# A change to a kernel

A Trainium2 kernel in raw Bass. Each change is traced through the code before it is run; then its result is given, and at the end why.

## The inputs

The reference program's inputs, by name, type and shape:

~~~text
L0_attn_x: float32 [4, 1024, 256]
L0_attn_w_qkv: float32 [768, 256]
L0_attn_b_qkv: float32 [768]
L0_attn_w_out: float32 [256, 256]
L0_attn_b_out: float32 [256]
L0_ffn_topk_idx: int32 [2, 128, 4]
L0_ffn_topk_weight: float32 [2, 128, 4]
L0_ffn_gate_weight: float32 [16, 176, 256]
L0_ffn_up_weight: float32 [16, 176, 256]
L0_ffn_down_weight: float32 [16, 256, 176]
L1_attn_w_qkv: float32 [256, 768]
L1_attn_b_qkv: float32 [768]
L1_attn_w_proj: float32 [256, 256]
L1_attn_b_proj: float32 [256]
L1_ffn_weight: float32 [256, 256]
L1_ffn_bias: float32 [256]
~~~

## The kernel

This version passes the check below. Parts that the changes do not touch are left out, as marked.

~~~python
from contextlib import ExitStack
import numpy as np
import concourse.bass as bass
from concourse import mybir
F32 = mybir.dt.float32
BF16 = mybir.dt.bfloat16
I32 = mybir.dt.int32
ALU = mybir.AluOpType
ACT = mybir.ActivationFunctionType
AX_X = mybir.AxisListType.X
P = 128
B, S, D = 4, 1024, 256
NH, HD = 16, 16
DC = D // P
NT = B * S // P
TB = S // P
NG = 4
GH = NH // NG
VW = P // GH
C = 512
NE, FI, TOPK = 16, 176, 4
FC = FI // 2
MT_TILES = 2
EPS = 1e-5
MASKED = -1e30
OFFSET = 16.0
PARTS = 3
QK_ROWS = 6 * HD
POS_ROWS = 12
MAX_ROWS = PARTS
K_MAX = QK_ROWS + POS_ROWS
K_EXP = K_MAX + MAX_ROWS
Q_RUNS = [(0, 0, 3), (3, 0, 2), (5, 0, 1)]
K_RUNS = [(0, 0), (1, 0), (2, 0), (3, 1), (4, 1), (5, 2)]
LOADS = len(Q_RUNS) + len(K_RUNS) + 3
SLOTS = 4
LEAD = 11
GROUPS = B * NG
DEPTH = 3
PROBS = 4
FREE = 1
def maximum_units():
    units = []
    for cls in (0, 1):
        for n in range(1, 5):
            per = 4 // n if n < 3 else 1
            for h in range(0, GH, per):
                units.append((cls, list(range(h, h + per)), 4 * cls + n - 1, cls * C, n * P))
    for qb in range(4, 8):
        for h in range(GH):
            units.append((2, [h], qb, 0, C))
    return units
MAX_UNITS = maximum_units()
BLOCKS = [(kb, qc) for kb in range(TB) for qc in range(kb * P // C, S // C)]
DIAGONAL = [BLOCKS.index((kb, kb * P // C)) for kb in range(TB)]
ORDER = ("EEEMMEEMEMEEMEMEVEEEMMEEMEMEMEMEEMVEEEMMEMVEEEMMEMVEEEMMEMV"
         "EEEMMEMVEEEMMEMMVEEEMMEMVEEEMVEMMMVMMVMMV")
def attention_steps():
    ahead = []
    for g in range(GROUPS + 2):
        units = [("M", g, i) for i in range(len(MAX_UNITS))]
        ahead += units[:3] + [("T", g - 1)] + units[3:] + [("F", g)]
    per_group = len(MAX_UNITS) + 2
    assert ORDER.count("M") == per_group
    def real(steps):
        return [s for s in steps if 0 <= s[1] < GROUPS]
    at = per_group + LEAD
    before, groups = real(ahead[:at]), []
    for g in range(GROUPS):
        own = {"E": iter([("E", g, n, h) for n in range(len(BLOCKS)) for h in range(GH)]),
               "V": iter([("V", g, n) for n in range(len(BLOCKS))]),
               "M": iter(ahead[at:at + per_group])}
        at += per_group
        steps = []
        for kind in ORDER:
            steps.append(next(own[kind]))
            if kind == "V" and BLOCKS[steps[-1][2]] in ((3, 0), (7, 1)):
                steps.append(("O", g, BLOCKS[steps[-1][2]][1]))
        assert all(next(i, None) is None for i in own.values())
        groups.append(real(steps))
    return before, groups
def relative(groups, it):
    return [(s[0], s[1] - NG * it, *s[2:]) for group in groups[NG * it:NG * (it + 1)] for s in group]
BEFORE, STEPS = attention_steps()
BODY = relative(STEPS, 0)
LAST = relative(STEPS, B - 1)
assert BODY == relative(STEPS, 1) == relative(STEPS, B - 2)
def banks(steps):
    return sum(s[0] in "MT" for s in steps)
def sandwich(nc, io, out):
    with ExitStack() as ctx:
        def sb(name, shape, dt=F32):
            return ctx.enter_context(nc.sbuf_tensor(name, shape, dt))
        in_use = []
        def sem(name):
            in_use.append(nc.alloc_semaphore(name))
            return in_use[-1]
        def stage_ends():
            nc.clear_and_free_semaphores(in_use)
            nc.all_engine_barrier()
            in_use.clear()
        q_dram = nc.dram_tensor("q_parts", [B, NG, PARTS, HD, GH, S], BF16).ap()
        k_dram = nc.dram_tensor("k_parts", [B, NG, PARTS, HD, GH, S], BF16).ap()
        v_dram = nc.dram_tensor("values", [B, NG, P, TB, P], F32).ap()
        o_dram = nc.dram_tensor("heads", [B, NG, P, S], F32).ap()
        i_dram = nc.dram_tensor("inverses", [B * NH, S], F32).ap()
        x = sb("x", [P, NT, D])
        w_qkv = sb("w_qkv", [P, 2, DC, 3 * D])
        b_qk = sb("b_qk", [P, 2, 4])
        b_v = sb("b_v", [P, 2, D])
        w_out = sb("w_out", [P, 2, DC, D])
        b_out = sb("b_out", [P, 2, D])
        ident = sb("ident", [P, P])
        ident_b = sb("ident_b", [P, P], BF16)
        mask_max = sb("mask_max", [P, P], BF16)
        eps = sb("eps", [P, 1])
        stats = sb("stats", [P, 2, 4, 6])
        moments = sb("moments", [P, 2, 4, 2])
        rstd = sb("rstd", [P, 2, 4])
        shift = sb("shift", [P, 2, 4])
        norm = sb("norm", [P, 2, 4, D])
        normT = sb("normT", [P, 2, DC * C])
# ... lines 123 to 154 stand in the diff
                q_dram=q_dram, k_dram=k_dram, v_dram=v_dram, o_dram=o_dram, pos_q=io["pos_q"], pos_k=io["pos_k"]))
            stage_ends()
            project_out(nc, sem, layer, dict(
                x=x, w_out=w_out, b_out=b_out, eps=eps, stats=stats, moments=moments, rstd=rstd, shift=shift, norm=norm, big=big, o_dram=o_dram, i_dram=i_dram))
            stage_ends()
            if layer == 0:
                experts(nc, sem, io, dict(
                    x=x, ident=ident, eps=eps, stats=stats, moments=moments, rstd=rstd, shift=shift, norm=norm, normT=normT,
                    big=big, ring=ring, accs=accs))
                stage_ends()
        linear(nc, sem, io, out, dict(
            x=x, ident=ident, eps=eps, stats=stats, moments=moments, rstd=rstd, shift=shift, norm=norm, normT=normT,
            big=big, ring=ring))
def project_qkv(nc, sem, layer, t):
    x, norm, normT = t["x"], t["norm"], t["normT"]
    stats, moments, rstd = t["stats"], t["moments"], t["rstd"]
    big, ring, accs = t["big"], t["ring"], t["accs"]
    scale = (0.25, 0.0625)[layer]
    n = f"p{layer}_"
    stats_done = sem(n + "stats_done")
    stats_seen = sem(n + "stats_seen")
    moments_done = sem(n + "moments_done")
    std_done = sem(n + "std_done")
    rstd_done = sem(n + "rstd_done")
    norm_done = sem(n + "norm_done")
    transposed = sem(n + "transposed")
    normT_done = sem(n + "normT_done")
    qk_made = sem(n + "qk_made")
    qk_left = sem(n + "qk_left")
    rest_done = sem(n + "rest_done")
    mid_done = sem(n + "mid_done")
    low_done = sem(n + "low_done")
    v_made = sem(n + "v_made")
    v_left = sem(n + "v_left")
# ... lines 189 to 194 stand in the diff
          nc.Block() as block):
# ... lines 196 to 201 stand in the diff
            sp.sem_inc(stored[1], FREE)
            with sp.Fori(0, B) as b:
                for u in range(2):
                    k = 2 * b + u
                    for m in range(4):
                        sp.wait_ge(low_done, FREE + 4 * k + m + 1)
                        dram = (t["q_dram"], t["k_dram"])[m // 2]
                        for g in range(2):
                            dst = dram[bass.ds(b, 1), 2 * (m % 2) + g, :, :, :, u * C:(u + 1) * C]
                            sp.dma_start(dst.rearrange("b part r j t -> (b r j) part t"),
                                         parts[64 * g:64 * g + 64, u, m]).then_inc(stored[u], 16)
                    sp.wait_ge(v_left, FREE + 4 * k + 4)
                    for g in range(NG):
                        dst = t["v_dram"][bass.ds(b, 1), g, :, 4 * u:4 * u + 4, :]
                        sp.dma_start(dst.rearrange("b p s c -> (b p) s c"),
# ... lines 217 to 328 stand in the diff
    with ExitStack() as ctx:
        def sb(name, shape, dt=F32):
            return ctx.enter_context(nc.sbuf_tensor(n + name, shape, dt))
        qT = sb("qT", [P, SLOTS, GH, S], BF16)
        kT = sb("kT", [P, SLOTS, GH, S], BF16)
        val = sb("val", [P, SLOTS, TB, P])
        prob = sb("prob", [P, PROBS, GH, C])
        tops = sb("tops", [P, SLOTS, 3, 4, GH])
        rest = sb("rest", [P, SLOTS, 2 * 4 * GH])
        topp = sb("topp", [P, SLOTS, PARTS, GH, 8], BF16)
        topT = sb("topT", [PARTS * GH * 8, SLOTS, P], BF16)
        heads = sb("heads", [P, 2, C])
        arrived = [sem(n + f"arrived{i}") for i in range(SLOTS)]
        toprows = [sem(n + f"toprows{i}") for i in range(SLOTS)]
        ring_made = sem(n + "ring_made")
        ring_free = sem(n + "ring_free")
        scores_made = sem(n + "scores_made")
        scores_free = sem(n + "scores_free")
        prob_used = sem(n + "prob_used")
        heads_left = sem(n + "heads_left")
        top_merged = sem(n + "top_merged")
        top_high = sem(n + "top_high")
        top_rest = sem(n + "top_rest")
        top_mid = sem(n + "top_mid")
        top_low = sem(n + "top_low")
        stored = [sem(n + f"stored{i}") for i in range(2)]
        def loop(eng, run):
            run(BEFORE, 0, 0)
            with eng.Fori(0, B - 1) as it:
                run(BODY, it, banks(BEFORE))
            run(LAST, B - 1, banks(BEFORE))
# ... lines 360 to 364 left out
        with nc.Block() as block:
            @block.sync
            def _(sp):
                def load(it, g):
                    s, more = where(g)
                    b = bass.ds(it + more, 1)
                    for block0, part, count in Q_RUNS:
                        sp.dma_start(qT[block0 * HD:(block0 + count) * HD, s],
                                     t["q_dram"][b, s, part:part + count].rearrange("b a r j t -> (b a r) j t"))\
                            .then_inc(arrived[s], 16)
                    for block0, part in K_RUNS:
                        sp.dma_start(kT[block0 * HD:(block0 + 1) * HD, s],
                                     t["k_dram"][b, s, part].rearrange("b r j t -> (b r) j t"))\
                            .then_inc(arrived[s], 16)
                    sp.dma_start(qT[QK_ROWS:K_MAX, s], t["pos_q"][layer, s]).then_inc(arrived[s], 16)
                    sp.dma_start(kT[QK_ROWS:K_EXP, s], t["pos_k"][layer, s]).then_inc(arrived[s], 16)
                    sp.dma_start(val[:, s], t["v_dram"][b, s].rearrange("b p k c -> (b p) k c"))\
                        .then_inc(arrived[s], 16)
                def run(steps, it, first):
                    r = 0
                    for step in steps:
                        g = step[1]
                        s, more = where(g)
# ... lines 388 to 396 left out
                        if step[0] == "O":
                            qc = step[2]
                            sp.wait_ge(heads_left, 2 + 2 * (NG * it + g) + qc + 1)
                            dst = t["o_dram"][bass.ds(it, 1), g, :, qc * C:(qc + 1) * C]
                            sp.dma_start(dst.rearrange("b r t -> (b r) t"), heads[:, qc, :])\
                                .then_inc(stored[qc], 16)
# ... lines 403 to 405 left out
                for i in range(SLOTS):
                    sp.sem_inc(toprows[i], FREE)
                for qc in range(2):
                    sp.sem_inc(stored[qc], FREE)
# ... lines 410 to 412 left out
                for qc in range(2):
                    sp.wait_ge(stored[qc], FREE + 16 * GROUPS)
            @block.tensor
            def _(pe):
                pe.sem_inc(prob_used, PROBS)
                def run(steps, it, first):
                    r = 0
                    for step in steps:
                        g = step[1]
                        s, more = where(g)
# ... lines 423 to 427 left out
                        if step[0] == "M":
                            cls, hs, qb, k0, keys = MAX_UNITS[step[2]]
                            if step[2] == 0:
                                pe.wait_ge(arrived[s], 16 * LOADS * (it + more + 1))
                            pe.wait_ge(ring_free, made + 1)
                            for i, h in enumerate(hs):
                                cols = ring[:, bank, i * keys:(i + 1) * keys]
                                last = nc.tensor.matmul(cols, qT[0:K_MAX, s, h, qb * P:(qb + 1) * P],
                                                        kT[0:K_MAX, s, h, k0:k0 + keys],
                                                        start=i == 0, stop=cls == 2, skip_group_check=True)
                                if cls < 2:
                                    last = nc.tensor.matmul(cols[:, keys - P:keys], t["ident_b"][:], t["mask_max"][:],
                                                            start=False, stop=True, skip_group_check=True)
                            last.then_inc(ring_made, 1)
                        if step[0] == "T":
                            pe.wait_ge(top_low, G + 1)
                            pe.wait_ge(ring_free, made + 1)
                            nc.tensor.transpose(ring[:, bank, 0:P // 2].bitcast(BF16)[0:PARTS * GH * 8, :],
                                                topp[:, s].rearrange("p a h q -> p (a h q)"), t["ident_b"][:])\
                                .then_inc(ring_made, 1)
                        if step[0] == "E":
# ... lines 449 to 452 left out
                            if n == 0 and h == 0:
                                pe.wait_ge(toprows[s], FREE + 16 * PARTS * (it + more + 1))
                            pe.wait_ge(scores_free, e + 1)
                            q0, q1 = max(kb * P, qc * C), (qc + 1) * C
                            last = nc.tensor.matmul(scores[:, slot, 0:q1 - q0],
# ... lines 458 to 460 left out
                            last.then_inc(scores_made, 1)
                        if step[0] == "V":
# ... lines 463 to 465 left out
                            if n in DIAGONAL:
                                pe.wait_ge(causal, TB * G + DIAGONAL.index(n) + 1)
# ... lines 468 to 471 left out
                            q0, q1 = max(kb * P, qc * C), (qc + 1) * C
                            for h in range(GH):
                                last = nc.tensor.matmul(accs[h * VW:(h + 1) * VW, qc, q0 - qc * C:C],
                                                        val[:, s, kb, h * VW:(h + 1) * VW],
# ... lines 476 to 478 left out
                            last.then_inc(prob_used, 1)
                loop(pe, run)
            @block.scalar
            def _(act):
                act.sem_inc(scores_free, DEPTH)
                act.sem_inc(heads_left, 2)
                def run(steps, it, _):
                    for step in steps:
                        G = NG * it + step[1]
                        if step[0] == "E":
# ... lines 489 to 492 left out
                            width = (qc + 1) * C - max(kb * P, qc * C)
# ... lines 494 to 498 left out
                        if step[0] == "O":
                            qc = step[2]
                            act.wait_ge(prob_used, PROBS + n_blocks * G + BLOCKS.index((4 * qc + 3, qc)) + 1)
                            act.wait_ge(stored[qc], FREE + 16 * G)
                            nc.scalar.copy(heads[:, qc, :], accs[:, qc, :]).then_inc(heads_left, 1)
                loop(act, run)
            @block.vector
            def _(dve):
                dve.sem_inc(ring_free, DEPTH)
                def run(steps, it, first):
                    r = 0
                    for step in steps:
                        g = step[1]
                        s, more = where(g)
# ... lines 513 to 518 left out
                        if step[0] == "M":
                            cls, hs, qb, _, keys = MAX_UNITS[step[2]]
                            nc.vector.reduce_max(
                                tops[:, s, cls, qb % 4, hs[0]:hs[-1] + 1],
                                ring[:, bank, 0:len(hs) * keys].rearrange("p (h k) -> p h k", k=keys),
                                axis=AX_X).then_inc(ring_free, 1)
                        if step[0] == "F":
# ... lines 526 to 533 left out
                            nc.vector.tensor_scalar(part(0), top, OFFSET, -1.0, ALU.add, ALU.mult)\
                                .then_inc(top_high, 1)
                            dve.wait_ge(top_high, G + 1)
                            nc.vector.scalar_tensor_tensor(left, top, OFFSET, part(0), ALU.add, ALU.add)\
                                .then_inc(top_rest, 1)
                            dve.wait_ge(top_rest, G + 1)
                            nc.vector.tensor_scalar(part(1), left, -1.0, None, ALU.mult).then_inc(top_mid, 1)
                            dve.wait_ge(top_mid, G + 1)
                            nc.vector.scalar_tensor_tensor(part(2), left, -1.0, part(1), ALU.mult, ALU.subtract)\
                                .then_inc(top_low, 1)
                        if step[0] == "T":
                            dve.wait_ge(toprows[s], FREE + 16 * PARTS * (it + more))
                            nc.vector.tensor_copy(topT[:, s, :],
                                                  ring[:, bank, 0:P // 2].bitcast(BF16)[0:PARTS * GH * 8, :])\
# ... lines 548 to 550 left out
            def _(pool):
                def run(steps, it, _):
                    for step in steps:
                        if step[0] == "E" and step[2] in DIAGONAL and step[3] == GH - 1:
                            G, n = NG * it + step[1], step[2]
                            pool.wait_ge(scores_free, DEPTH + GH * (n_blocks * G + n + 1))
                            pool.sem_inc(exps_seen, 1)
# ... lines 558 to 562 left out
def project_out(nc, sem, layer, t):
    x, y = t["x"], t["norm"]
    stats, moments, rstd, shift, big = t["stats"], t["moments"], t["rstd"], t["shift"], t["big"]
    n = f"o{layer}_"
# ... lines 567 to 570 left out
    scaled = sem(n + "scaled")
    y_made = sem(n + "y_made")
    y_left = sem(n + "y_left")
    stats_done = sem(n + "stats_done")
    stats_seen = sem(n + "stats_seen")
    moments_done = sem(n + "moments_done")
    std_done = sem(n + "std_done")
    rstd_done = sem(n + "rstd_done")
# ... lines 579 to 581 left out
    with (nc.sbuf_tensor(n + "heads_in", [P, 2, DC, C], F32) as heads_in,
          nc.sbuf_tensor(n + "inverse", [P, 2, DC, C], F32) as inverse,
          nc.sbuf_tensor(n + "denominators", [P, C], F32) as den, nc.Block() as block):
        rows = t["o_dram"].rearrange("b g (j r) t -> (b g j) r t", r=VW)
        halves = t["i_dram"].rearrange("h (u t) -> (h u) t", u=2)
        @block.sync
        def _(sp):
            sp.dma_start(den[:], rows[:, HD, :].rearrange("h (u t) -> h u t", u=2)).then_inc(den_loaded, 16)
# ... lines 590 to 592 left out
            with sp.Fori(0, B) as b:
                for u in range(2):
                    sp.wait_ge(y_made, FREE + 4 * b)
                    for c in range(DC):
                        heads = bass.ds(NH * b + c * NH // 2, NH // 2)
                        sp.dma_start(heads_in[:, u, c], rows[heads, 0:HD, u * C:(u + 1) * C])\
                            .then_inc(arrived[u], 16)
                        src = t["i_dram"][heads, u * C:(u + 1) * C].rearrange("h (o t) -> h o t", o=1)
                        sp.dma_start(inverse[:, u, c], src.to_broadcast([NH // 2, HD, C])).then_inc(arrived[u], 16)
        @block.gpsimd
        def _(pool):
            with pool.Fori(0, B) as b:
                for u in range(2):
                    pool.wait_ge(arrived[u], 16 * 2 * DC * (b + 1))
                    nc.gpsimd.tensor_tensor(heads_in[:, u], heads_in[:, u], inverse[:, u], ALU.mult)\
                        .then_inc(scaled, 1)
        @block.tensor
        def _(pe):
            pe.sem_inc(y_made, FREE)
            with pe.Fori(0, B) as b:
                for u in range(2):
                    pe.wait_ge(scaled, 2 * b + u + 1)
                    pe.wait_ge(y_left, FREE + 4 * b)
                    for s in range(4):
                        for c in range(DC):
                            last = nc.tensor.matmul(big[:, u, s * D:(s + 1) * D],
                                                    heads_in[:, u, c, s * P:(s + 1) * P], t["w_out"][:, layer, c, :],
                                                    start=c == 0, stop=c == DC - 1)
                        if s % 2:
                            last.then_inc(y_made, 1)
        @block.vector
        def _(dve):
            dve.sem_inc(y_left, FREE)
            dve.sem_inc(x_done, FREE)
            dve.wait_ge(den_loaded, 16)
            nc.vector.reciprocal(den[:], den[:]).then_inc(den_inverted, 1)
            with dve.Fori(0, B) as b:
                for u in range(2):
                    k = 2 * b + u
                    for half in range(2):
# ... lines 633 to 635 left out
                        nc.vector.tensor_tensor(
                            y[:, u, 2 * half:2 * half + 2, :],
                            big[:, u, half * C:(half + 1) * C].rearrange("p (s d) -> p s d", d=D),
                            t["b_out"][:, layer:layer + 1, :].to_broadcast([P, 2, D]), ALU.add).then_inc(y_left, 1)
                    dve.wait_ge(y_left, FREE + 2 * k + 2)
                    for s in range(4):
                        nc.vector.bn_stats(stats[:, u, s, :], y[:, u, s, :]).then_inc(stats_done, 1)
                    dve.wait_ge(stats_done, 4 * k + 4)
                    dve.sem_inc(stats_seen, 1)
                    for s in range(4):
                        nc.vector.bn_aggr(moments[:, u, s, :], stats[:, u, s, :]).then_inc(moments_done, 1)
                for u in range(2):
                    k = 2 * b + u
                    dve.wait_ge(std_done, k + 1)
                    nc.vector.reciprocal(rstd[:, u, :], rstd[:, u, :]).then_inc(rstd_done, 1)
                    dve.wait_ge(rstd_done, k + 1)
                    nc.vector.scalar_tensor_tensor(shift[:, u, :], moments[:, u, :, 0], -1.0, rstd[:, u, :],
                                                   ALU.mult, ALU.mult).then_inc(shift_done, 1)
                for u in range(2):
                    k = 2 * b + u
                    for s in range(4):
                        dve.wait_ge(y_done, 4 * k + s + 1)
                        here = x[:, bass.ds(8 * b + 4 * u + s, 1), :]
                        nc.vector.tensor_tensor(here, here, y[:, u, s:s + 1, :], ALU.add).then_inc(x_done, 1)
        @block.scalar
        def _(act):
            with act.Fori(0, B) as b:
                for u in range(2):
                    act.wait_ge(moments_done, 4 * (2 * b + u) + 4)
                    nc.scalar.activation(rstd[:, u, :], moments[:, u, :, 1], ACT.Sqrt, bias=t["eps"][:, 0:1])\
                        .then_inc(std_done, 1)
                for u in range(2):
                    k = 2 * b + u
                    act.wait_ge(shift_done, k + 1)
                    for s in range(4):
                        nc.scalar.activation(y[:, u, s, :], y[:, u, s, :], ACT.Identity,
                                             bias=shift[:, u, s:s + 1], scale=rstd[:, u, s:s + 1])\
                            .then_inc(y_done, 1)
def experts(nc, sem, io, t):
    x, norm, normT, big, ring, accs = t["x"], t["norm"], t["normT"], t["big"], t["ring"], t["accs"]
    stats, moments, rstd, shift = t["stats"], t["moments"], t["rstd"], t["shift"]
    nt = MT_TILES
    with ExitStack() as ctx:
# ... lines 679 to 695 left out
        moments_done = sem("e_moments_done")
        std_done = sem("e_std_done")
        share_done = sem("e_share_done")
        norm_done = sem("e_norm_done")
        transposed = sem("e_transposed")
        normT_done = sem("e_normT_done")
# ... lines 702 to 709 left out
        with nc.Block() as block:
            @block.sync
            def _(sp):
                sp.dma_start(idx[:], io["topk_idx"].rearrange("(n p) k -> p n k", p=P)).then_inc(routing, 16)
                sp.dma_start(chosen_w[:], io["topk_weight"].rearrange("(n p) k -> p n k", p=P)).then_inc(routing, 16)
                sp.dma_start(expert_no[:], io["expert_no"]).then_inc(routing, 16)
# ... lines 716 to 724 left out
            def _(dve):
                dve.sem_inc(act_done, FREE)
                dve.sem_inc(actT_done, FREE)
# ... lines 728 to 735 left out
                dve.sem_inc(moments_done, 1)
                dve.wait_ge(std_done, 1)
                link(nc.vector.reciprocal(rstd[:, 0, 0:nt], rstd[:, 0, 0:nt]))
                for s in range(nt):
                    nc.vector.tensor_scalar(norm[:, 0, s, :], x[:, s, :], moments[:, 0, s, 0:1], rstd[:, 0, s:s + 1],
                                            ALU.subtract, ALU.mult).then_inc(norm_done, 1)
# ... lines 742 to 752 left out
                dve.sem_inc(share_done, 1)
                dve.wait_ge(transposed, 1)
                nc.vector.tensor_copy(normT[:, 0, 0:DC * nt * P], big[:, 0, 0:DC * nt * P]).then_inc(normT_done, 1)
                with dve.Fori(0, NE // 2) as i:
                    for e in range(2):
                        dve.wait_ge(gate_done, nt * (2 * i + e) + nt)
                        dve.wait_ge(act_transposed, FREE + 2 * i)
                        for s in range(nt):
                            nc.vector.scalar_tensor_tensor(
                                act_in[:, e, s, :], gated[:, e, s, :], share[:, s, 0, bass.ds(2 * i + e, 1)],
                                big[:, e, s * C + FI:s * C + 2 * FI], ALU.mult, ALU.mult).then_inc(act_done, 1)
                    for e in range(2):
                        dve.wait_ge(act_transposed, FREE + 2 * i + e + 1)
                        dve.wait_ge(down_done, FREE + 2 * i)
                        nc.vector.tensor_copy(act_inT[:, e].rearrange("p c t -> p (c t)"),
                                              ring[0:FC, e, :]).then_inc(actT_done, 1)
# ... lines 769 to 773 left out
                dve.sem_inc(moments_done, 1)
                dve.wait_ge(std_done, 2)
# ... lines 776 to 781 left out
            def _(act):
                def root(n):
                    act.wait_ge(moments_done, n)
                    nc.scalar.activation(rstd[:, 0, 0:nt], moments[:, 0, 0:nt, 1], ACT.Sqrt, bias=t["eps"][:, 0:1])\
                        .then_inc(std_done, 1)
# ... lines 787 to 796 left out
            def _(pe):
                pe.sem_inc(down_done, FREE)
                pe.sem_inc(act_transposed, FREE)
                pe.wait_ge(norm_done, nt)
                for s in range(nt):
                    for c in range(DC):
                        last = nc.tensor.transpose(big[:, 0, (c * nt + s) * P:(c * nt + s + 1) * P],
                                                   norm[:, 0, s, c * P:(c + 1) * P], t["ident"][:])
                last.then_inc(transposed, 1)
                pe.wait_ge(normT_done, 1)
# ... lines 807 to 809 left out
                with pe.Fori(0, NE // 2) as i:
                    for e in range(2):
                        pe.wait_ge(w_arrived[e], 32 * (i + 1))
                        pe.wait_ge(act_done, FREE + nt * 2 * i)
                        for s in range(nt):
                            for c in range(DC):
                                last = nc.tensor.matmul(big[:, e, s * C:s * C + 2 * FI],
                                                        normT[:, 0, (c * nt + s) * P:(c * nt + s + 1) * P],
                                                        w_in[:, e, c, :], start=c == 0, stop=c == DC - 1)
                            last.then_inc(in_made, 1)
                    for e in range(2):
                        pe.wait_ge(act_done, FREE + nt * (2 * i + e) + nt)
                        pe.wait_ge(actT_done, FREE + 2 * i)
                        for c in range(2):
                            for s in range(nt):
                                last = nc.tensor.transpose(ring[0:FC, e, (c * nt + s) * P:(c * nt + s + 1) * P],
                                                           act_in[:, e, s, c * FC:(c + 1) * FC], t["ident"][:])
                        last.then_inc(act_transposed, 1)
                    for e in range(2):
                        pe.wait_ge(actT_done, FREE + 2 * i + e + 1)
                        for s in range(nt):
                            for c in range(2):
                                last = nc.tensor.matmul(accs[:, 0, s * D:(s + 1) * D],
                                                        act_inT[:, e, c, s * P:(s + 1) * P], w_down[:, e, c, :],
                                                        start=False, stop=True, skip_group_check=True)
                        last.then_inc(down_done, 1)
def linear(nc, sem, io, out, t):
    x, norm, normT, big, ring = t["x"], t["norm"], t["normT"], t["big"], t["ring"]
    stats, moments, rstd, shift = t["stats"], t["moments"], t["rstd"], t["shift"]
    with ExitStack() as ctx:
# ... lines 840 to 846 left out
        bias = sb("bias", [P, 1, D])
# ... lines 848 to 851 left out
        loaded = sem("l_loaded")
# ... lines 853 to 857 left out
        stats_done = sem("l_stats_done")
        stats_seen = sem("l_stats_seen")
        moments_done = sem("l_moments_done")
        std_done = sem("l_std_done")
        rstd_done = sem("l_rstd_done")
        norm_done = sem("l_norm_done")
        transposed = sem("l_transposed")
        normT_done = sem("l_normT_done")
# ... lines 866 to 876 left out
        with nc.Block() as block:
            @block.sync
            def _(sp):
                sp.dma_start(w[:], io["w_ffn"].rearrange("(c p) i -> p c i", p=P)).then_inc(loaded, 16)
                sp.dma_start(bias[:, 0, :], io["b_ffn"]).then_inc(loaded, 16)
                with sp.Fori(0, B) as b:
                    for u in range(2):
                        sp.wait_ge(x_done, FREE + 8 * b + 4 * u + 4)
                        dst = out[bass.ds(b, 1), u * C:(u + 1) * C, :]
                        sp.dma_start(dst.rearrange("b (s p) d -> p (b s) d", p=P),
                                     x[:, bass.ds(8 * b + 4 * u, 4), :]).then_inc(written, 16)
                sp.wait_ge(written, 16 * 2 * B)
            @block.scalar
            def _(act):
                act.wait_ge(loaded, 32)
# ... lines 892 to 894 left out
                with act.Fori(0, B) as b:
                    for u in range(2):
                        act.wait_ge(moments_done, 4 * (2 * b + u) + 4)
                        nc.scalar.activation(rstd[:, u, :], moments[:, u, :, 1], ACT.Sqrt, bias=t["eps"][:, 0:1])\
                            .then_inc(std_done, 1)
                    for u in range(2):
                        act.wait_ge(transposed, FREE + 2 * b + u + 1)
                        act.wait_ge(y_made, FREE + 4 * b)
                        nc.scalar.copy(normT[:, u, :], big[:, u, :]).then_inc(normT_done, 1)
# ... lines 904 to 907 left out
                    for u in range(2):
                        k = 2 * b + u
                        act.wait_ge(shift_done, k + 1)
                        for s in range(4):
                            nc.scalar.activation(y[:, u, s, :], y[:, u, s, :], ACT.Identity,
                                                 bias=shift[:, u, s:s + 1], scale=rstdy[:, u, s:s + 1])\
                                .then_inc(y_done, 1)
            @block.vector
            def _(dve):
                dve.sem_inc(norm_done, FREE)
# ... lines 918 to 987 left out
            def _(pe):
# ... lines 989 to 991 left out
                for co in range(DC):
                    for ci in range(DC):
                        last = nc.tensor.transpose(ring[:, 0, ci * D + co * P:ci * D + (co + 1) * P],
# ... lines 995 to 997 left out
                with pe.Fori(0, B) as b:
                    for u in range(2):
# ... lines 1000 to 1002 left out
                        for s in range(4):
                            for c in range(DC):
                                last = nc.tensor.transpose(big[:, u, c * C + s * P:c * C + (s + 1) * P],
                                                           norm[:, u, s, c * P:(c + 1) * P], t["ident"][:])
                        last.then_inc(transposed, 1)
                    for u in range(2):
                        k = 2 * b + u
                        pe.wait_ge(normT_done, k + 1)
                        for s in range(4):
                            for c in range(DC):
                                last = nc.tensor.matmul(big[:, u, s * D:(s + 1) * D],
# ... lines 1014 to 1052 left out
    w_qkv = np.stack([a["L0_attn_w_qkv"].T, a["L1_attn_w_qkv"]])[:, :, order]
    b_qkv = np.stack([a["L0_attn_b_qkv"], a["L1_attn_b_qkv"]])
    w_out = np.stack([a["L0_attn_w_out"].T, a["L1_attn_w_proj"]])
# ... lines 1056 to 1077 left out
    io = {name: nc.dram_tensor(f"in_{name}", v.shape, mybir.dt.from_np(v.dtype), kind="ExternalInput").ap()
          for name, v in arrays.items()}
# ... lines 1080 to 1083 left out
~~~

## The check

Each version is built for the chip and then run in the instruction-level simulator with its race detector on. The run must end, and the outputs must be finite and agree with the reference within bounds. A version can fail by a data race, a semaphore race, a deadlock, NaN or inf, wrong values, a read of memory that it has not written, or a refusal by the build. The simulator fills memory that was never written with NaN and refuses most reads of bytes that still belong to an earlier tile. The race detector takes semaphore waits and drains, with what follows from them, as order. Queue order serves between TensorE's matmuls and transposes, except in the row-tile case below; on another engine it does not order a compute instruction's write after an earlier compute instruction's read, whatever the distance. It also counts as data races, when nothing orders them, two engines on one PSUM bank and 32-partition quadrant, reads included; two matmuls from different row tiles of one tiling mode into one bank and quadrant; and two Pool instructions in which different Q7 cores both read or both write the same 16 partitions, the cores being counted from each operand's start partition. A wait on an engine's compute instruction covers its earlier compute instructions. Most reads of SBUF or PSUM bytes last written under another tensor's name are refused, padding included.

## Change 1, to the kernel above

~~~diff
--- before.py
+++ after.py
@@ -123,32 +123,27 @@
         psum = ctx.enter_context(nc.psum_tensor("psum", [P, 8, C], F32))
         big = psum[:, 0:4, :].rearrange("p (u h) c -> p u (h c)", u=2)
         ring, accs = psum[:, 4:6, :], psum[:, 6:8, :]
-        loaded = sem("loaded")
-        scaled = sem("scaled")
+        loaded, weights_loaded, eps_set = sem("loaded"), sem("weights_loaded"), sem("eps_set")
+        small = [(ident[:], io["ident"]), (b_qk[:], io["b_qk"]), (b_v[:], io["b_v"])]
+        later = [(w_out[:], io["w_out"]), (b_out[:], io["b_out"]), (ident_b[:], io["ident_b"]),
+                 (mask_max[:], io["mask_max"])]
         with nc.Block() as block:
-            loads = [(x[:], io["x"].rearrange("(t p) d -> p t d", p=P)),
-                     (w_qkv[:], io["w_qkv"]), (b_qk[:], io["b_qk"]), (b_v[:], io["b_v"]),
-                     (w_out[:], io["w_out"]), (b_out[:], io["b_out"]),
-                     (ident[:], io["ident"]), (ident_b[:], io["ident_b"]),
-                     (mask_max[:], io["mask_max"])]
             @block.sync
             def _(sp):
-                for dst, src in loads:
+                for dst, src in small:
                     sp.dma_start(dst, src).then_inc(loaded, 16)
-                sp.wait_ge(loaded, 16 * len(loads))
+                sp.dma_start(w_qkv[:], io["w_qkv"]).then_inc(weights_loaded, 16)
+                for dst, src in later:
+                    sp.dma_start(dst, src).then_inc(weights_loaded, 16)
             @block.vector
             def _(dve):
-                nc.vector.memset(eps[:], EPS).then_inc(scaled, 1)
-                dve.wait_ge(loaded, 16 * len(loads))
-                for layer in range(2):
-                    nc.vector.tensor_scalar(b_qk[:, layer, 0:2], b_qk[:, layer, 0:2], (0.25, 0.0625)[layer], None,
-                                            ALU.mult).then_inc(scaled, 1)
-        stage_ends()
+                nc.vector.memset(eps[:], EPS).then_inc(eps_set, 1)
         for layer in range(2):
             project_qkv(nc, sem, layer, dict(
                 x=x, w_qkv=w_qkv, b_qk=b_qk, b_v=b_v, ident=ident, eps=eps, stats=stats, moments=moments, rstd=rstd,
                 norm=norm, normT=normT, big=big, ring=ring, accs=accs,
-                q_dram=q_dram, k_dram=k_dram, v_dram=v_dram))
+                q_dram=q_dram, k_dram=k_dram, v_dram=v_dram, x_dram=io["x"], loaded=loaded, loads=len(small),
+                weights_loaded=weights_loaded, weight_loads=1 + len(later), eps_set=eps_set))
             stage_ends()
             attend(nc, sem, layer, dict(
                 ident_b=ident_b, mask_max=mask_max, psum=psum,
@@ -189,6 +184,9 @@
     stored = [sem(n + f"stored{u}") for u in range(2)]
     ones_set = sem(n + "ones_set")
     stores = 4 * 2 + NG
+    if layer == 0:
+        x_arrived = sem(n + "x_arrived")
+        bias_scaled = sem(n + "bias_scaled")
     with (nc.sbuf_tensor(n + "qk32", [P, 4, C], F32) as qk32,
           nc.sbuf_tensor(n + "parts", [P, 2, 4, PARTS, C], BF16) as parts,
           nc.sbuf_tensor(n + "values", [P, 2, 4, NG, P], F32) as values,
@@ -196,6 +194,12 @@
         @block.gpsimd
         def _(pool):
             nc.gpsimd.memset(values[:], 1.0).then_inc(ones_set, 1)
+            if layer == 0:
+                with pool.Fori(0, B) as b:
+                    pool.dma_start(x[:, bass.ds(TB * b, TB), :],
+                                   t["x_dram"][bass.ds(S * b, S), :].rearrange("(t p) d -> p t d", p=P))\
+                        .then_inc(x_arrived, 16)
+                    pool.wait_ge(x_arrived, 16 * (b + 1))
         @block.sync
         def _(sp):
             sp.sem_inc(stored[0], FREE)
@@ -217,112 +221,166 @@
                                      values[:, u, :, g, :]).then_inc(stored[u], 16)
             for u in range(2):
                 sp.wait_ge(stored[u], FREE + 16 * stores * B)
+            if layer == 0:
+                sp.wait_ge(t["weights_loaded"], 16 * t["weight_loads"])
         @block.vector
         def _(dve):
             dve.sem_inc(norm_done, FREE)
             dve.sem_inc(low_done, FREE)
             dve.sem_inc(v_left, FREE)
+            def statistics(b, u):
+                k = 2 * b + u
+                if layer == 0:
+                    dve.wait_ge(x_arrived, 16 * (b + 1))
+                dve.wait_ge(norm_done, FREE + 8 * b)
+                for s in range(4):
+                    nc.vector.bn_stats(stats[:, u, s, :], x[:, bass.ds(8 * b + 4 * u + s, 1), :])\
+                        .then_inc(stats_done, 1)
+                dve.wait_ge(stats_done, 4 * k + 4)
+                dve.sem_inc(stats_seen, 1)
+                for s in range(4):
+                    nc.vector.bn_aggr(moments[:, u, s, :], stats[:, u, s, :]).then_inc(moments_done, 1)
+            def normalise(b, u):
+                k = 2 * b + u
+                dve.wait_ge(std_done, k + 1)
+                nc.vector.reciprocal(rstd[:, u, :], rstd[:, u, :]).then_inc(rstd_done, 1)
+                dve.wait_ge(rstd_done, k + 1)
+                dve.wait_ge(transposed, FREE + 2 * b)
+                for s in range(4):
+                    nc.vector.tensor_scalar(norm[:, u, s:s + 1, :], x[:, bass.ds(8 * b + 4 * u + s, 1), :],
+                                            moments[:, u, s, 0:1], rstd[:, u, s:s + 1],
+                                            ALU.subtract, ALU.mult).then_inc(norm_done, 1)
+            def split(b, u, m):
+                k = 2 * b + u
+                dve.wait_ge(qk_left, FREE + 2 * (4 * k + m) + 2)
+                nc.vector.tensor_tensor(qk32[:, m, :], qk32[:, m, :], parts[:, u, m, 0, :], ALU.subtract)\
+                    .then_inc(rest_done, 1)
+                dve.wait_ge(rest_done, 4 * k + m + 1)
+                nc.vector.tensor_copy(parts[:, u, m, 1, :], qk32[:, m, :]).then_inc(mid_done, 1)
+                dve.wait_ge(mid_done, 4 * k + m + 1)
+                nc.vector.tensor_tensor(parts[:, u, m, 2, :], qk32[:, m, :], parts[:, u, m, 1, :],
+                                        ALU.subtract).then_inc(low_done, 1)
+            def value(b, u, s):
+                dve.wait_ge(v_made, FREE + 2 * (2 * b + u) + s // 2 + 1)
+                if s == 0:
+                    dve.wait_ge(stored[u], FREE + 16 * stores * b)
+                dst = values[:, u, s].rearrange("p g (j c) -> p (g j) c", c=VW)[:, :, 0:HD]
+                nc.vector.tensor_tensor(
+                    dst, accs[:, s // 2, s % 2 * D:s % 2 * D + D].rearrange("p (h d) -> p h d", d=HD),
+                    t["b_v"][:, layer, :].rearrange("p (h d) -> p h d", d=HD), ALU.add).then_inc(v_left, 1)
+            def chunk(b, u, more):
+                if more:
+                    statistics(b + 1, u)
+                split(b, u, 0)
+                if more:
+                    normalise(b + 1, u)
+                for m in range(1, 4):
+                    split(b, u, m)
+                for s in range(4):
+                    value(b, u, s)
+            for u in range(2):
+                statistics(0, u)
+            for u in range(2):
+                normalise(0, u)
             dve.wait_ge(ones_set, 1)
-            with dve.Fori(0, B) as b:
+            if layer == 0:
+                dve.wait_ge(t["loaded"], 16 * t["loads"])
+                for other in range(2):
+                    nc.vector.tensor_scalar(t["b_qk"][:, other, 0:2], t["b_qk"][:, other, 0:2], (0.25, 0.0625)[other],
+                                            None, ALU.mult).then_inc(bias_scaled, 1)
+            with dve.Fori(0, B - 1) as b:
                 for u in range(2):
-                    k = 2 * b + u
-                    dve.wait_ge(norm_done, FREE + 8 * b)
-                    for s in range(4):
-                        nc.vector.bn_stats(stats[:, u, s, :], x[:, bass.ds(8 * b + 4 * u + s, 1), :])\
-                            .then_inc(stats_done, 1)
-                    dve.wait_ge(stats_done, 4 * k + 4)
-                    dve.sem_inc(stats_seen, 1)
-                    for s in range(4):
-                        nc.vector.bn_aggr(moments[:, u, s, :], stats[:, u, s, :]).then_inc(moments_done, 1)
-                for u in range(2):
-                    k = 2 * b + u
-                    dve.wait_ge(std_done, k + 1)
-                    nc.vector.reciprocal(rstd[:, u, :], rstd[:, u, :]).then_inc(rstd_done, 1)
-                    dve.wait_ge(rstd_done, k + 1)
-                    dve.wait_ge(transposed, FREE + 2 * b)
-                    for s in range(4):
-                        nc.vector.tensor_scalar(norm[:, u, s:s + 1, :], x[:, bass.ds(8 * b + 4 * u + s, 1), :],
-                                                moments[:, u, s, 0:1], rstd[:, u, s:s + 1],
-                                                ALU.subtract, ALU.mult).then_inc(norm_done, 1)
-                for u in range(2):
-                    k = 2 * b + u
-                    for m in range(4):
-                        dve.wait_ge(qk_left, FREE + 2 * (4 * k + m) + 2)
-                        nc.vector.tensor_tensor(qk32[:, m, :], qk32[:, m, :], parts[:, u, m, 0, :], ALU.subtract)\
-                            .then_inc(rest_done, 1)
-                        dve.wait_ge(rest_done, 4 * k + m + 1)
-                        nc.vector.tensor_copy(parts[:, u, m, 1, :], qk32[:, m, :]).then_inc(mid_done, 1)
-                        dve.wait_ge(mid_done, 4 * k + m + 1)
-                        nc.vector.tensor_tensor(parts[:, u, m, 2, :], qk32[:, m, :], parts[:, u, m, 1, :],
-                                                ALU.subtract).then_inc(low_done, 1)
-                    for s in range(4):
-                        dve.wait_ge(v_made, FREE + 2 * k + s // 2 + 1)
-                        if s == 0:
-                            dve.wait_ge(stored[u], FREE + 16 * stores * b)
-                        dst = values[:, u, s].rearrange("p g (j c) -> p (g j) c", c=VW)[:, :, 0:HD]
-                        nc.vector.tensor_tensor(
-                            dst, accs[:, s // 2, s % 2 * D:s % 2 * D + D].rearrange("p (h d) -> p h d", d=HD),
-                            t["b_v"][:, layer, :].rearrange("p (h d) -> p h d", d=HD), ALU.add).then_inc(v_left, 1)
+                    chunk(b, u, True)
+            for u in range(2):
+                chunk(B - 1, u, False)
         @block.scalar
         def _(act):
             act.sem_inc(normT_done, FREE)
             act.sem_inc(qk_left, FREE)
-            with act.Fori(0, B) as b:
+            def root(b, u):
+                act.wait_ge(moments_done, 4 * (2 * b + u) + 4)
+                nc.scalar.activation(rstd[:, u, :], moments[:, u, :, 1], ACT.Sqrt, bias=t["eps"][:, 0:1])\
+                    .then_inc(std_done, 1)
+            def copy(b, u):
+                act.wait_ge(transposed, FREE + 2 * b + u + 1)
+                act.wait_ge(v_made, FREE + 4 * b)
+                nc.scalar.copy(normT[:, u, :], big[:, u, :]).then_inc(normT_done, 1)
+            def evacuate(b, u, m):
+                k = 2 * b + u
+                act.wait_ge(qk_made, 4 * k + m + 1)
+                act.wait_ge(low_done, FREE + 4 * k)
+                for dst in (qk32[:, m, :], parts[:, u, m, 0, :]):
+                    nc.scalar.activation(dst, ring[:, m % 2, :], ACT.Identity, bias=t["b_qk"][:, layer, m:m + 1],
+                                         scale=scale if m < 2 else 1.0).then_inc(qk_left, 1)
+            def chunk(b, u, more):
+                act.wait_ge(stored[u], FREE + 16 * stores * b)
+                evacuate(b, u, 0)
+                if more:
+                    root(b + 1, u)
+                for m in range(1, 4):
+                    evacuate(b, u, m)
+                if more:
+                    copy(b + 1, u)
+            if layer == 0:
+                act.wait_ge(t["eps_set"], 1)
+            for u in range(2):
+                root(0, u)
+            for u in range(2):
+                copy(0, u)
+            if layer == 0:
+                act.wait_ge(bias_scaled, 2)
+            with act.Fori(0, B - 1) as b:
                 for u in range(2):
-                    act.wait_ge(moments_done, 4 * (2 * b + u) + 4)
-                    nc.scalar.activation(rstd[:, u, :], moments[:, u, :, 1], ACT.Sqrt, bias=t["eps"][:, 0:1])\
-                        .then_inc(std_done, 1)
-                for u in range(2):
-                    act.wait_ge(transposed, FREE + 2 * b + u + 1)
-                    act.wait_ge(v_made, FREE + 4 * b)
-                    nc.scalar.copy(normT[:, u, :], big[:, u, :]).then_inc(normT_done, 1)
-                for u in range(2):
-                    k = 2 * b + u
-                    act.wait_ge(stored[u], FREE + 16 * stores * b)
-                    for m in range(4):
-                        act.wait_ge(qk_made, 4 * k + m + 1)
-                        act.wait_ge(low_done, FREE + 4 * k)
-                        for dst in (qk32[:, m, :], parts[:, u, m, 0, :]):
-                            nc.scalar.activation(dst, ring[:, m % 2, :], ACT.Identity,
-                                                 bias=t["b_qk"][:, layer, m:m + 1],
-                                                 scale=scale if m < 2 else 1.0).then_inc(qk_left, 1)
+                    chunk(b, u, True)
+            for u in range(2):
+                chunk(B - 1, u, False)
         @block.tensor
         def _(pe):
             pe.sem_inc(transposed, FREE)
             pe.sem_inc(v_made, FREE)
-            with pe.Fori(0, B) as b:
+            def transpose(b, u):
+                pe.wait_ge(norm_done, FREE + 4 * (2 * b + u) + 4)
+                pe.wait_ge(normT_done, FREE + 2 * b)
+                for s in range(4):
+                    for c in range(DC):
+                        last = nc.tensor.transpose(big[:, u, c * C + s * P:c * C + (s + 1) * P],
+                                                   norm[:, u, s, c * P:(c + 1) * P], t["ident"][:])
+                last.then_inc(transposed, 1)
+            def products(b, u):
+                k = 2 * b + u
+                pe.wait_ge(normT_done, FREE + k + 1)
+                for m in range(4):
+                    if u or m >= 2:
+                        pe.wait_ge(qk_left, FREE + 2 * (4 * k + m - 1))
+                    else:
+                        pe.wait_ge(qk_left, FREE + 16 * b)
+                    for c in range(DC):
+                        last = nc.tensor.matmul(ring[:, m % 2, :],
+                                                t["w_qkv"][:, layer, c, m * P:(m + 1) * P],
+                                                normT[:, u, c * C:(c + 1) * C], start=c == 0, stop=c == DC - 1)
+                    last.then_inc(qk_made, 1)
+                for s in range(4):
+                    if s % 2 == 0:
+                        pe.wait_ge(v_left, FREE + 4 * k)
+                    for c in range(DC):
+                        last = nc.tensor.matmul(accs[:, s // 2, s % 2 * D:s % 2 * D + D],
+                                                normT[:, u, c * C + s * P:c * C + (s + 1) * P],
+                                                t["w_qkv"][:, layer, c, 2 * D:3 * D],
+                                                start=c == 0, stop=c == DC - 1)
+                    if s % 2:
+                        last.then_inc(v_made, 1)
+            if layer == 0:
+                pe.wait_ge(t["loaded"], 16 * t["loads"])
+            for u in range(2):
+                transpose(0, u)
+            if layer == 0:
+                pe.wait_ge(t["weights_loaded"], 16)
+            with pe.Fori(0, B - 1) as b:
                 for u in range(2):
-                    k = 2 * b + u
-                    pe.wait_ge(norm_done, FREE + 4 * k + 4)
-                    pe.wait_ge(normT_done, FREE + 2 * b)
-                    for s in range(4):
-                        for c in range(DC):
-                            last = nc.tensor.transpose(big[:, u, c * C + s * P:c * C + (s + 1) * P],
-                                                       norm[:, u, s, c * P:(c + 1) * P], t["ident"][:])
-                    last.then_inc(transposed, 1)
-                for u in range(2):
-                    k = 2 * b + u
-                    pe.wait_ge(normT_done, FREE + k + 1)
-                    for m in range(4):
-                        if u or m >= 2:
-                            pe.wait_ge(qk_left, FREE + 2 * (4 * k + m - 1))
-                        else:
-                            pe.wait_ge(qk_left, FREE + 16 * b)
-                        for c in range(DC):
-                            last = nc.tensor.matmul(ring[:, m % 2, :],
-                                                    t["w_qkv"][:, layer, c, m * P:(m + 1) * P],
-                                                    normT[:, u, c * C:(c + 1) * C], start=c == 0, stop=c == DC - 1)
-                        last.then_inc(qk_made, 1)
-                    for s in range(4):
-                        if s % 2 == 0:
-                            pe.wait_ge(v_left, FREE + 4 * k)
-                        for c in range(DC):
-                            last = nc.tensor.matmul(accs[:, s // 2, s % 2 * D:s % 2 * D + D],
-                                                    normT[:, u, c * C + s * P:c * C + (s + 1) * P],
-                                                    t["w_qkv"][:, layer, c, 2 * D:3 * D],
-                                                    start=c == 0, stop=c == DC - 1)
-                        if s % 2:
-                            last.then_inc(v_made, 1)
+                    products(b, u)
+                    transpose(b + 1, u)
+            for u in range(2):
+                products(B - 1, u)
 def attend(nc, sem, layer, t):
     scores, ring, accs = t["psum"][:, 0:DEPTH, :], t["psum"][:, DEPTH:2 * DEPTH, :], t["psum"][:, 6:8, :]
     n = f"a{layer}_"
~~~

### Trace

1. The hunks in order.
   - Setup: `loaded` now covers three loads. `weights_loaded` covers w_qkv plus four `later` loads. `eps_set` replaces `scaled`. The x load, the final wait, the b_qk scaling and the first `stage_ends()` go.
   - `project_qkv` gains `x_arrived` and `bias_scaled` in layer 0.
   - Pool loads x in four DMAs, each with its own wait.
   - SP waits for all of `weights_loaded` at the end.
   - DVE, ACT and PE are turned into pipelines in which batch b + 1's statistics, transposes and copies run inside batch b's loop body. They touch stats, moments, rstd, norm, normT, `big`, `ring`, `accs`, qk32, parts and values, with the semaphores of the stage.

2. Lifetime of the new semaphores. `loaded`, `weights_loaded` and `eps_set` are appended to `in_use`. The next `stage_ends()` comes after layer 0's `project_qkv`. By then SP has passed `sp.wait_ge(t["weights_loaded"], 16 * t["weight_loads"])`, which is 80 = 16 * 5, so no DMA is still counting when they are cleared. `loaded` reaches 48, and PE waits for 48. Layer 1 reads none of them. That question closes.

3. The x load. Pool issues x tiles 8b to 8b+7 with +16 and then waits for `16 * (b + 1)`. Only one DMA is in flight on `x_arrived`, so 16, 32, 48 and 64 each mean a landed batch. `statistics(b, u)` waits for `16 * (b + 1)` before `bn_stats`. `normalise` follows on the same engine, behind that wait. x is covered.

4. eps and the bias. ACT waits for `eps_set` before `root(0, 0)`. DVE waits for all 48 of `loaded`, scales b_qk and increments `bias_scaled` twice. ACT waits for 2 before any `evacuate`. b_v is read by DVE after that same wait for 48, and ident by PE after its own. All have an order.

5. w_qkv. PE does `pe.wait_ge(t["weights_loaded"], 16)` before the products. The w_qkv DMA adds 16 to `weights_loaded`, but four more DMAs on the same SP queue add 16 each with no wait between them. Does 16 mean that w_qkv has landed? The Trainium skill's DMA page says that each participating engine posts its own +1, that completion is not FIFO per issuing engine, and that two in-flight DMAs on one semaphore can fill each other's count. So the wait for 16 can be met by parts of several loads. This is a possible fault of kind C, with the matmul's read of w_qkv behind it. Whether it is reported depends on how the simulator posts DMA counts.

6. DVE's own order, first trips. The prologue runs statistics (0,0), (0,1), then normalise (0,0), (0,1), giving `norm_done` = 1 + 8 = 9. In `chunk(0, 0, True)`, `statistics(1, 0)` waits for 1 + 8 = 9, so the earlier reads of moments and rstd are done. `normalise(1, 0)` waits for `std_done` 3 and for `transposed` 1 + 2 = 3, which PE reaches with both prologue transposes. rstd is rewritten by ACT only after `moments_done`, which follows that `norm_done` wait. These reuses are ordered.

7. PE, first trip. Prologue: transposes (0,0) and (0,1) take `transposed` to 3. ACT's `copy(0, u)` waits for 2 and 3 on `transposed`, and for `FREE + 4 * 0` = 1 on `v_made`, which the initial `sem_inc` gives. `normT_done` becomes 3. `products(0, 0)` waits for `normT_done` 2. m = 0 and m = 1 wait for `qk_left` 1. m = 2 waits for 1 + 2 * 1 = 3 and m = 3 for 5. ACT's `evacuate(0, 0, 0)` and `evacuate(0, 0, 1)` provide those. The V products end with two increments, so `v_made` = 3.

8. ACT through `chunk(0, 0, True)`. `stored[0]` is 1, as needed. `evacuate(0, 0, 0)` takes `qk_left` to 3. `root(1, 0)` waits for `moments_done` 12, which DVE reaches in `statistics(1, 0)` with no need of ACT beyond the prologue. Evacuations 1 to 3 take `qk_left` to 9. Last comes `copy(1, 0)`:
   - `act.wait_ge(transposed, FREE + 2 * b + u + 1)` with b = 1, u = 0: 4.
   - `act.wait_ge(v_made, FREE + 4 * b)`: 5.

   PE's `transpose(1, 0)` follows `products(0, 0)`. It needs `norm_done` 13, given by `normalise(1, 0)`, and `normT_done` 3. So `transposed` reaches 4 and the first wait is met.

9. Who brings `v_made` from 3 to 5? Only `last.then_inc(v_made, 1)` in `products(0, 1)`, with k = 1. Its waits:
   - m = 0: `qk_left` 1 + 2 * (4 + 0 - 1) = 7, met by 9.
   - m = 1: 1 + 2 * 4 = 9, met.
   - m = 2: 1 + 2 * 5 = 11, not met.

   Increments 10 and 11 are those of `evacuate(0, 1, 0)`. That sits in `chunk(0, 1, True)`, which ACT issues after `copy(1, 0)`. ACT's queue is strict FIFO by the PSUM page, so the later evacuation cannot pass the waiting copy. The value products of `products(0, 1)` come after its m loop on PE, so they cannot run first either.

10. Could another increment break it? `v_made` is incremented only by PE: `sem_inc(v_made, FREE)` once, and two per `products`. `qk_left` is incremented only by ACT: `sem_inc(qk_left, FREE)`, and two per `evacuate`. DVE needs `qk_left` 11 for `split(0, 1, 0)` and stalls as well. SP then stalls on `low_done`. So ACT holds at `v_made` 5 with the value 3, and PE holds at `qk_left` 11 with the value 9. The old order had the copies of a batch before all of its evacuations, where `4 * b` named only finished products. In the new place the copy for b + 1 with u = 0 demands the products of chunk 1 of the current batch.

11. The remaining places, briefly. In the last chunks `more` is False, so no copy is there to block, but the run never gets to them. `values` is set to 1.0 by Pool before `ones_set`, which DVE waits for ahead of the first `value`. The compute operands are those of the passing code; no new memory kind appears.

12. Weighing. The cycle of steps 8 to 10 is met in the first loop trip of layer 0 and does not depend on timing. The shared `weights_loaded` count of step 5 is reached earlier in time, but it is a fault only where increments of different DMAs mix or where the detector refuses the wait. The certain one ranks first: the forecast is a hang, with ACT in `copy(1, 0)` and PE in `products(0, 1)` at m = 2, and a semaphore race as the second possibility.

Verdict before the run: it deadlocks (chance of passing: 3 in 100).

### Result

The version failed with a semaphore race.

~~~text
SemaphoreRace: PE (I-805) waits for semaphore $101 weights_loaded >= 16, which can be met by SP (I-55) (incremented it to 16) and also by SP (I-59) (incremented it to 80): on hardware the wait may pass after either.
~~~

## Trying a fix

Step 5 found it: PE's wait for 16 on `weights_loaded` can be met by SP I-55, at 16, or by SP I-59, at 80. `w_qkv` needs a semaphore apart from the `later` loads. The patch also removes the wait behind the deadlock of steps 8 to 10.

~~~diff
--- before.py
+++ after.py
@@ -125,4 +125,5 @@
         ring, accs = psum[:, 4:6, :], psum[:, 6:8, :]
         loaded, weights_loaded, eps_set = sem("loaded"), sem("weights_loaded"), sem("eps_set")
+        later_loaded = sem("later_loaded")
         small = [(ident[:], io["ident"]), (b_qk[:], io["b_qk"]), (b_v[:], io["b_v"])]
         later = [(w_out[:], io["w_out"]), (b_out[:], io["b_out"]), (ident_b[:], io["ident_b"]),
@@ -135,5 +136,5 @@
                 sp.dma_start(w_qkv[:], io["w_qkv"]).then_inc(weights_loaded, 16)
                 for dst, src in later:
-                    sp.dma_start(dst, src).then_inc(weights_loaded, 16)
+                    sp.dma_start(dst, src).then_inc(later_loaded, 16)
             @block.vector
             def _(dve):
@@ -144,5 +145,5 @@
                 norm=norm, normT=normT, big=big, ring=ring, accs=accs,
                 q_dram=q_dram, k_dram=k_dram, v_dram=v_dram, x_dram=io["x"], loaded=loaded, loads=len(small),
-                weights_loaded=weights_loaded, weight_loads=1 + len(later), eps_set=eps_set))
+                weights_loaded=weights_loaded, later_loaded=later_loaded, later_loads=len(later), eps_set=eps_set))
             stage_ends()
             attend(nc, sem, layer, dict(
@@ -223,5 +224,5 @@
                 sp.wait_ge(stored[u], FREE + 16 * stores * B)
             if layer == 0:
-                sp.wait_ge(t["weights_loaded"], 16 * t["weight_loads"])
+                sp.wait_ge(t["later_loaded"], 16 * t["later_loads"])
         @block.vector
         def _(dve):
@@ -304,5 +305,4 @@
             def copy(b, u):
                 act.wait_ge(transposed, FREE + 2 * b + u + 1)
-                act.wait_ge(v_made, FREE + 4 * b)
                 nc.scalar.copy(normT[:, u, :], big[:, u, :]).then_inc(normT_done, 1)
             def evacuate(b, u, m):
~~~

Only `w_qkv` now counts on `weights_loaded`, so 16 is its whole load; SP waits for 64 from the four `later` loads. The copy keeps its `transposed` wait: `transpose(b + 1, u)` follows `products(b, u)` on PE, so the old reads of `normT` are covered and the cycle is open. The risk is a further fault in the new order that the early report hid. The recounted waits of `project_qkv` show none, which makes a pass likely. Chance of passing: 86 in 100.

The patched version passed the check.

The pass confirms that the two changes together suffice: `w_qkv` counts alone on `weights_loaded`, and `copy` goes by `transposed`. No run tested either hunk alone, so the hang of steps 8 to 10 rests on the recount; the patched version was not run on a chip. The patch cures the fault. The four `later` loads keep their overlap, waited for as 64 by SP, and no order is added.

## Why change 1 failed

The check lists a semaphore race among the failures, and the message shows the rule for loads that share a semaphore: a load's increment that a wait does not count must be ordered after the wait, or after the increments that the wait counts. The `later` loads were ordered after neither. Before the change, SP and DVE each waited for `16 * len(loads)`, and a full count says that all have landed.

The second fault has its own rule: a wait must name work that can finish without anything queued behind the wait on its own engine. In the old order a batch's copies stood before all of its evacuations. The removed wait was not needed: `transpose(b + 1, u)` comes after `products(b, u)` on PE, so `transposed` covers those reads of `normT`.

A chip could be harmed by the first fault too. The Trainium skill's DMA page says that each participating engine posts its own +1, that completion is not FIFO per issuing engine, and that two loads in flight on one semaphore were seen to let a wait pass over stale data. The matmul could read `w_qkv` before it lands; this was not run.

The trace in hindsight. Step 5 had the fault, yet ended "Whether it is reported depends on how the simulator posts DMA counts". The message settles that: the detector refuses a wait for part of the count of DMAs that nothing orders, though one of them brought the count to exactly 16 in the run. Step 12 then ranked it as merely possible, although it noted that this count is "reached earlier in time": the wait stands before PE's loop, while the hang lies in the first loop trip.

The recount of steps 7 to 10 holds, but no run reached this hang. The patched version lacks it: `copy(1, 0)` now needs only `transposed` 4, which `transpose(1, 0)` supplies right after `products(0, 0)`.

To carry over. When a full wait on several DMAs is split so that one consumer starts early, check that every other load on the early wait's semaphore is ordered after that wait or after the loads that it counts, or give those loads another semaphore: a partial count over loads in flight together does not say which of them landed.
